# A change to a kernel

A Trainium2 kernel in raw Bass. Each change is traced through the code before it is run; then its result is given, and at the end why.

## The inputs

From the reference program:

~~~python
kernel_name = 'mk_sandwich_d4_jaxref_r8_53e42c'
~~~

The reference program's inputs, by name, type and shape:

~~~text
L0_attn_x: float32 [2, 1024, 512]
L0_attn_Wq: float32 [512, 16, 32]
L0_attn_bq: float32 [16, 32]
L0_attn_Wk: float32 [512, 16, 1]
L0_attn_bk: float32 [16, 1]
L0_attn_Wv: float32 [512, 16, 1]
L0_attn_bv: float32 [16, 1]
L0_ffn_gate_w: float32 [1792, 512]
L0_ffn_gate_su: float32 [1792, 4]
L0_ffn_gate_sv: float32 [4, 512]
L0_ffn_up_w: float32 [1792, 512]
L0_ffn_up_su: float32 [1792, 4]
L0_ffn_up_sv: float32 [4, 512]
L0_ffn_down_w: float32 [512, 1792]
L0_ffn_down_su: float32 [512, 4]
L0_ffn_down_sv: float32 [4, 1792]
L1_attn_Wqkv: float32 [512, 544]
L1_attn_Wo: float32 [512, 512]
L1_ffn_sign: float32 [512, 512]
L1_ffn_scale: float32 []
L2_attn_in_proj_w: float32 [10304, 512]
L2_attn_conv_weight: float32 [6144, 4]
L2_attn_conv_bias: float32 [6144]
L2_attn_dt_bias: float32 [64]
L2_attn_A_log: float32 [64]
L2_attn_D: float32 [64]
L2_attn_norm_weight: float32 [4096]
L2_attn_out_proj_w: float32 [512, 4096]
L2_ffn_scaling0: float32 [512]
L2_ffn_scaling2: float32 [512]
L2_ffn_scaling4: float32 [512]
L2_ffn_bias: float32 [512]
L2_ffn_w1_bits: int32 [512, 512]
L2_ffn_w3_bits: int32 [512, 512]
L3_attn_Wqkv: float32 [512, 384]
L3_attn_bqkv: float32 [384]
L3_attn_Wo: float32 [128, 512]
L3_attn_bo: float32 [512]
L3_ffn_gate_qweight: int32 [64, 1376]
L3_ffn_gate_scales: float16 [4, 1376]
L3_ffn_gate_zeros: int32 [4, 172]
L3_ffn_up_qweight: int32 [64, 1376]
L3_ffn_up_scales: float16 [4, 1376]
L3_ffn_up_zeros: int32 [4, 172]
L3_ffn_down_qweight: int32 [172, 512]
L3_ffn_down_scales: float16 [11, 512]
L3_ffn_down_zeros: int32 [11, 64]
~~~

## The kernel

This version passes the check below. Parts that the changes do not touch are left out, as marked.

~~~python
from contextlib import ExitStack, contextmanager
import numpy as np
import concourse.bass as bass
from concourse import mybir
F32 = mybir.dt.float32
F16 = mybir.dt.float16
I32 = mybir.dt.int32
ALU = mybir.AluOpType
ACT = mybir.ActivationFunctionType
AXX = mybir.AxisListType.X
ds = bass.ds
P = 128
# ... lines 13 to 15 left out
TPB = NT // NB
NG = 4
GT = NT // NG
GW = GT * P
C = 512
KT = C // P
EPS = 1e-5
WS = 64.0
ACTS = 64.0
H0, D0 = 32, 16
F0 = 1792 // P
RANK = 4
# ... lines 28 to 30 left out
    def add(self, n=1):
        self.off += n
# ... lines 33 to 37 left out
        self.eng, self.sem = eng, sem
# ... lines 39 to 59 left out
def build(nc, A, start=0, stop=8):
    yb = 1 if start == 0 else 0
    ctx = ExitStack()
    with ctx:
        def sb(name, shape, dt):
            return ctx.enter_context(nc.sbuf_tensor(name, shape, dt))
        def sem(name):
            return ctx.enter_context(nc.semaphore(name))
# ... lines 68 to 77 left out
        epsc = sb("epsc", [P, 8], F32)
# ... lines 79 to 103 left out
        x_sd = sem("x_sd")
# ... lines 105 to 108 left out
        xt_ok = sem("xt_ok")
        x_in = [sem(f"x_in{q}") for q in range(4)]
        x_out = sem("x_out")
        consts_ok = sem("consts_ok")
# ... lines 113 to 115 left out
        class Tail:
# ... lines 117 to 134 left out
            def act_y_norm(act, r, j, y):
                q = j % 2
                act.wait_ge(y_rs, r + 1)
                nc.scalar.activation(tmp[:, q, :], y, ACT.Identity, bias=rs[:, 0, q, 1:2],
                                     scale=rs[:, 0, q, 0:1]).then_inc(y_norm, 1)
# ... lines 140 to 163 left out
            def act_x_norm(act, n, t, j):
                q = j % 2
                act.wait_ge(x_rs, n + 1)
                nc.scalar.activation(xn[:, q, :], x[:, t, :], ACT.Identity, bias=rs[:, 1, q, 1:2],
                                     scale=rs[:, 1, q, 0:1]).then_inc(x_norm, 1)
# ... lines 169 to 177 left out
            def pe_x(pe, n, j, first=False):
                pe.wait_ge(x_norm, n + 1)
                if not first:
                    pe.wait_ge(xt_ok, n)
# ... lines 182 to 185 left out
            def act_hi(act, n, t):
                act.wait_ge(x_tr, n + 1)
                nc.scalar.activation(xt_hi[:, :, ds(t * P, P)], ps_t[:, :, :], ACT.Copy).then_inc(xt_h, 1)
            @staticmethod
            def dve_lo(dve, n, t):
                dve.wait_ge(xt_h, n + 1)
                nc.vector.tensor_tensor(xt_lo[:, :, ds(t * P, P)], ps_t[:, :, :], xt_hi[:, :, ds(t * P, P)],
                                        ALU.subtract).then_inc(xt_ok, 1)
# ... lines 194 to 264 left out
        FRONT = 136896
        w0q = carve(57344, [KT, D0, H0], F32)
        b0q = carve(65536, [D0, H0], F32)
        w0 = carve(FRONT, [KT, QKV0], F32)
        b0 = carve(FRONT + 768, [QKV0], F32)
        qkv0 = carve(FRONT + 960, [GT, QKV0], F32)
        lg0 = carve(FRONT + 1728, [GT, D0, D0], F32)
        pv0 = carve(FRONT + 5824, [GT, D0, D0], F32)
        mx0 = carve(FRONT + 9920, [GT, D0], F32)
        sm0 = carve(FRONT + 10176, [GT, D0], F32)
        o0 = carve(FRONT + 10432, [GT, D0], F32)
        sq0 = carve(FRONT + 10688, [GT, D0], F32)
        sc0 = carve(FRONT + 10944, [4, GT], F32)
# ... lines 278 to 281 left out
        rs0 = carve(FRONT + 15104, [2, 2, GT], F32)
        sd0 = carve(FRONT + 15168, [2, GT], F32)
        a0_in = sem("a0_in")
# ... lines 285 to 291 stand in the diff
        gh = carve(0, [KT, FW], F16)
        gl = carve(14336, [KT, FW], F16)
        uh = carve(2 * 14336, [KT, FW], F16)
        ul = carve(3 * 14336, [KT, FW], F16)
        dh = carve(4 * 14336, [F0, C], F16)
        dl = carve(5 * 14336, [F0, C], F16)
        hid_h = carve(86016, [F0, GW], F16)
        hid_l = carve(86016 + 14336, [F0, GW], F16)
# ... lines 300 to 306 stand in the diff
        fac_w = carve(86016, [FW], F32)
        fac_n = carve(93184, [3, C], F32)
        fac_wh = carve(133120, [FW], F16)
        fac_nh = carve(FRONT + 11776, [3, C], F16)
        QW = FW // 4
        chunks = []
        for c in range(4):
            for k in range(KT):
                for m, (h_, l_) in enumerate(((gh, gl), (uh, ul))):
                    chunks.append((m, k, slice(c * QW, (c + 1) * QW), h_[:, k, c * QW:(c + 1) * QW],
                                   l_[:, k, c * QW:(c + 1) * QW]))
        for f in range(F0):
            chunks.append((2, f, slice(0, C), dh[:, f, :], dl[:, f, :]))
        GATED1 = len(chunks) - F0
# ... lines 321 to 323 left out
        for kind, g in (("x0", 0), ("x0", 1), ("ln", 0), ("x0", 2), ("ln", 1), ("tail", 0), ("x0", 3), ("ln", 2), ("tail", 1),
                        ("ln", 3), ("tail", 2), ("tail", 3)):
            SEQ0 += [(kind, g * GT + j) for j in range(GT)]
        BATCH0 = [n for n in range(0, len(SEQ0), GT) if SEQ0[n][0] != "tail"]
        ATTN0 = ("qkv", "logits", "maxima", "weights", "means", "add")
# ... lines 329 to 369 stand in the diff
                    steps.append(("norm", n + j + 2))
# ... lines 371 to 398 stand in the diff
                steps.append(("hidden", g))
                chunk(len(chunks))
                steps += [("tile", g, j) for j in range(GT)]
# ... lines 402 to 404 left out
        w1_raw = [sem(f"w1_raw{q}") for q in range(RAW1)]
        w1_fac = sem("w1_fac")
        w1_made = sem("w1_made")
        w1_ps = sem("w1_ps")
        w1_eff = sem("w1_eff")
        w1_hi = sem("w1_hi")
        w1_lo = sem("w1_lo")
# ... lines 412 to 417 left out
        def pe_ffn(pe, s, F, gh, gl, uh, ul, dh, dl, hh, hl, w_ok, n_w, base, done=None, last_layer=False, n_down=None,
                   n_block=None):
            pe.wait_ge(w_ok, n_w)
            def group(g, carry=False):
                pe.wait_ge(xt_ok, g * GT + (NT * s + GT))
                cols = ds(g * GW, GW)
# ... lines 424 to 458 left out
        def act_ffn(act, s, F, hh, base, eps, sg, hd, y=y_psum, last_layer=False, before=None, beside=None):
            def group(g, carry=False):
                for f in range(F):
# ... lines 462 to 466 left out
                    nc.scalar.activation(sg[:, f % 2, :], ps_g[:, b, :], ACT.Silu, scale=1.0 / WS).then_inc(silu_ok, 1)
                    if f:
                        act.wait_ge(hid_ok, i)
                        nc.scalar.activation(hh[:, f - 1, :], hd[:, (f - 1) % 2, :], ACT.Copy).then_inc(hid_hi, 1)
# ... lines 471 to 475 left out
                nc.scalar.activation(hh[:, F - 1, :], hd[:, (F - 1) % 2, :], ACT.Copy).then_inc(hid_hi, 1)
# ... lines 477 to 483 left out
        def dve_ffn(dve, ch, s, F, hh, hl, base, sg, hd, y=y_psum, last_layer=False, beside=None):
            def group(g, carry=False):
                for f in range(F):
# ... lines 487 to 494 left out
                    if f:
                        dve.wait_ge(hid_hi, i)
                        nc.vector.tensor_tensor(hl[:, f - 1, :], hd[:, (f - 1) % 2, :], hh[:, f - 1, :],
                                                ALU.subtract).then_inc(hid_lo, 1)
# ... lines 499 to 503 left out
                nc.vector.tensor_tensor(hl[:, F - 1, :], hd[:, (F - 1) % 2, :], hh[:, F - 1, :],
                                        ALU.subtract).then_inc(hid_lo, 1)
# ... lines 506 to 514 left out
        QR = 3 * D2
# ... lines 516 to 626 left out
        def steps2():
            steps, r, rows, slot3 = [], 0, 0, -1
# ... lines 629 to 929 left out
        def arena_free(eng, layer):
            if layer > start:
                if layer == 1:
                    eng.wait_ge(xt_ok, 2 * NT)
# ... lines 934 to 937 left out
        def load_x(sp, q):
            xin = A["L0_attn_x"].rearrange("b (t p) c -> p (b t) c", p=P)
            sp.dma_start(x[:, q * 4:(q + 1) * 4, :], xin[:, q * 4:(q + 1) * 4, :]).then_inc(x_in[q], 16)
        def sp_l0_attn(sp):
            sp.dma_start(w0q, A["L0_attn_Wq"].rearrange("(k p) d h -> p k d h", p=P)).then_inc(a0_in, 16)
            sp.dma_start(w0[:, :, D0:2 * D0], A["L0_attn_Wk"].rearrange("(k p) d h -> p k (d h)", p=P)).then_inc(a0_in, 16)
            sp.dma_start(w0[:, :, 2 * D0:], A["L0_attn_Wv"].rearrange("(k p) d h -> p k (d h)", p=P)).then_inc(a0_in, 16)
            row = lambda n, w: A[n].rearrange("a b -> (a b)").rearrange("(o n) -> o n", o=1).broadcast_to([P, w])
            sp.dma_start(b0q.rearrange("p d h -> p (d h)"), row("L0_attn_bq", C)).then_inc(a0_in, 16)
            sp.dma_start(b0[:, D0:2 * D0], row("L0_attn_bk", D0)).then_inc(a0_in, 16)
# ... lines 948 to 964 stand in the diff
                name = ("gate_wT", "up_wT", "down_wT")[m]
                sp.dma_start(raw1[:, i % RAW1, 0:w], A[name][k * P:(k + 1) * P, cols]).then_inc(w1_raw[i % RAW1], 16)
        def sp_out(sp):
            xout = A["out"].rearrange("b (t p) c -> p (b t) c", p=P)
            for q in range(4):
                if stop > 1:
                    sp.wait_ge(x_new, (stop - start - yb - 1) * NT + (q + 1) * 4)
                else:
                    sp.wait_ge(xt_ok, 2 * NT)
# ... lines 974 to 979 stand in the diff
            for i, e in ((0, EPS), (1, EPS * (WS * ACTS) ** 2), (2, EPS * WS ** 2), (4, -0.5)):
                nc.gpsimd.memset(epsc[:, i:i + 1], float(e)).then_inc(consts_ok, 1)
        def pool_l0(pool):
            for what, n, *f in STEPS0:
                if what == "var":
                    b = BATCH0.index(n)
                    if b >= 2:
                        pool.wait_ge(x_norm, BATCH0[b - 2] + GT)
                    pool.wait_ge(x_mv, n + GT)
                    nc.gpsimd.tensor_tensor(rs0[:, b % 2, 0, :], sd0[:, b % 2, :], epsc[:, 4:5].broadcast_to([P, GT]),
                                            ALU.pow).then_inc(x_sd, GT)
                elif what == "means":
                    pool.wait_ge(a0_var, 2 * n + 1)
                    nc.gpsimd.tensor_tensor(sc0[:, 2, :], sc0[:, 1, :], epsc[:, 4:5].broadcast_to([P, GT]),
                                            ALU.pow).then_inc(a0_var, 1)
                elif what == "chunk":
                    if n < len(chunks):
                        w = chunks[n][2].stop - chunks[n][2].start
                        raw = raw1[:, n % RAW1, 0:w]
# ... lines 999 to 1016 stand in the diff
                    last.then_inc(x_tr, 1)
                elif what == "qkv":
# ... lines 1019 to 1025 stand in the diff
                            last = three(pe, psum[:, 7 if n else 2, j * QKV0:(j + 1) * QKV0], xt_hi[:, k, cols],
                                         xt_lo[:, k, cols], w0h[:, k, :], w0l[:, k, :], k == 0, k == KT - 1)
                    last.then_inc(a0_qkv, 1)
                elif what == "chunk":
                    for i in ((0, 1) if n == 0 else (n + 1,)):
                        if i < len(chunks):
# ... lines 1032 to 1034 left out
                elif what == "carry":
                    Tail.pe_x(pe, entry0("tail", n * GT + GT - 1), GT - 1)
                elif what == "tile":
# ... lines 1038 to 1042 left out
                    for f in range(F0):
                        if j == 0:
                            pe.wait_ge(hid_lo, g * F0 + f + 1)
                            if g == 0:
                                if f == 0:
                                    pe.wait_ge(w1_rk, len(chunks))
                                pe.wait_ge(w1_lo, GATED1 + f + 1)
# ... lines 1050 to 1054 left out
        def pe_l0_block(pe, what, g, f):
            i, cols, fc = g * F0 + f, slice(g * GW, (g + 1) * GW), slice(f * P, (f + 1) * P)
            bank = 2 * (f % 2) + (what == "up")
            high, low = (gh, gl) if what == "gate" else (uh, ul)
            if what == "gate":
                if f == 0:
                    pe.wait_ge(xt_ok, entry0("ln", g * GT) + GT)
                if f >= 2:
                    pe.wait_ge(hid_ok, i - 1)
                if g == 0:
                    pe.wait_ge(w1_lo, block1(f))
            for k in range(KT):
                last = three(pe, ps_g[:, bank, :], high[:, k, fc], low[:, k, fc], xt_hi[:, k, cols], xt_lo[:, k, cols],
                             k == 0, k == KT - 1)
            last.then_inc(gate_ready if what == "gate" else up_ready, 1)
        def rank(pe, i):
# ... lines 1071 to 1077 stand in the diff
                nc.tensor.matmul(ps_y[:, i % 2, 0:w], fac_nh[0:FR, m, k * P:(k + 1) * P], fac_wh[0:FR, cols],
                                 start=True, stop=True).then_inc(w1_ps, 1)
            else:
# ... lines 1081 to 1093 stand in the diff
                        act.wait_ge(x_tr, n - 1)
                    nc.scalar.activation(xn[:, n % 2, :], x[:, SEQ0[n][1], :], ACT.Identity, bias=rs0[:, b, 1, j:j + 1],
                                         scale=rs0[:, b, 0, j:j + 1]).then_inc(x_norm, 1)
                elif what == "hi":
                    i = SEQ0[n][1]
                    act.wait_ge(x_tr, n + 1)
                    nc.scalar.activation(xt_hi[:, :, ds(i * P, P)], psum[:, bank0(n), :].rearrange("p (k c) -> p k c", k=KT),
                                         ACT.Copy).then_inc(xt_h, 1)
                elif what == "qkv" and n == 0:
# ... lines 1103 to 1110 stand in the diff
                        act.wait_ge(w1_ps, n + 1)
                        if n >= 2:
# ... lines 1113 to 1123 stand in the diff
                    act.wait_ge(gate_ready, i + 1)
                    if f >= 2:
                        act.wait_ge(hid_ok, i - 1)
                    nc.scalar.activation(sg1[:, f % 2, :], ps_g[:, 2 * (f % 2), :], ACT.Silu, scale=1.0 / WS).then_inc(silu_ok, 1)
                elif what == "up":
                    if f[0]:
                        act_l0_high(act, n, f[0] - 1)
                    if n == 1 and f[0] in WITHIN2:
                        k = WITHIN2.index(f[0])
                        act.wait_ge(a2_in, 32 * (k // 2 + 1))
                        nc.scalar.activation(a2_wh[:, k, :], a2_raw[:, k % 2, :], ACT.Copy, scale=WS).then_inc(a2_whi, 1)
                elif what == "hidden":
                    act_l0_high(act, n, F0 - 1)
                elif what == "carry":
                    Tail.act_hi(act, entry0("tail", n * GT + GT - 1), n * GT + GT - 1)
                elif what == "tile":
                    j = f[0]
                    i = n * GT + j
                    e = entry0("tail", i)
# ... lines 1143 to 1145 left out
                    if j:
                        Tail.act_hi(act, e - 1, i - 1)
        def act_l0_high(act, g, f):
            act.wait_ge(hid_ok, g * F0 + f + 1)
# ... lines 1150 to 1159 stand in the diff
                                                   op0=ALU.mult, op1=ALU.subtract).then_inc(w1_made, 1)
                elif what == "stat":
                    kind, i = SEQ0[n]
                    b, j = BATCH0.index(n // GT * GT) % 2, n % GT
                    if j == 0:
                        if kind == "x0":
# ... lines 1166 to 1171 left out
                elif what == "var":
                    b = BATCH0.index(n) % 2
                    ch.wait(ch())
                    nc.vector.tensor_scalar(sd0[:, b, :], mv0[:, b, :, 1], 1.0, float(EPS), ALU.mult, ALU.add).then_inc(x_mv, GT)
                elif what == "scale":
# ... lines 1177 to 1179 left out
                                                   op0=ALU.mult, op1=ALU.mult).then_inc(x_rs, GT)
                elif what == "lo":
                    kind, i = SEQ0[n]
# ... lines 1183 to 1193 stand in the diff
                        nc.vector.scalar_tensor_tensor(out=w0l, in0=w0, scalar=WS, in1=w0h, op0=ALU.mult,
                                                       op1=ALU.subtract).then_inc(a0_w, 1)
                    dve.wait_ge(a0_qkv, n + 1)
                    psq = psum[:, 7 if n else 2, 0:GT * QKV0].rearrange("p (j w) -> p j w", j=GT)
                    ch.link(nc.vector.scalar_tensor_tensor(out=qkv0, in0=psq, scalar=1.0 / WS,
                                                           in1=b0.unsqueeze(1).broadcast_to([P, GT, QKV0]),
                                                           op0=ALU.mult, op1=ALU.add))
                    ch.mark(nc.vector.tensor_tensor(lg0, qkv0[:, :, 0:D0].unsqueeze(3).broadcast_to([P, GT, D0, D0]),
                                                    qkv0[:, :, D0:2 * D0].unsqueeze(2).broadcast_to([P, GT, D0, D0]),
                                                    ALU.mult))
                elif what == "logits":
                    ch.wait(ch())
                    ch.link(nc.vector.tensor_reduce(mx0, lg0, AXX, ALU.max))
# ... lines 1207 to 1213 stand in the diff
                elif what == "weights":
                    ch.wait(ch())
                    nc.vector.reciprocal(sm0, sm0)
                    ch.link(nc.vector.tensor_reduce(o0, pv0, AXX, ALU.add))
                    ch.link(nc.vector.tensor_tensor(o0, o0, sm0, ALU.mult))
                    ch.link(nc.vector.tensor_reduce(sc0[:, 0, :], o0, AXX, ALU.add))
                    ch.mark(nc.vector.tensor_scalar(sc0[:, 0, :], sc0[:, 0, :], 1.0 / D0, None, ALU.mult))
                elif what == "means":
                    ch.wait(ch())
                    ch.link(nc.vector.tensor_tensor(o0, o0, sc0[:, 0, :].unsqueeze(2).broadcast_to([P, GT, D0]),
                                                    ALU.subtract))
                    ch.link(nc.vector.tensor_tensor(sq0, o0, o0, ALU.mult))
                    ch.link(nc.vector.tensor_reduce(sc0[:, 3, :], sq0, AXX, ALU.add))
                    nc.vector.tensor_scalar(sc0[:, 1, :], sc0[:, 3, :], 1.0 / D0, float(EPS), ALU.mult,
# ... lines 1228 to 1235 left out
                elif what == "up":
# ... lines 1237 to 1246 left out
                    if g == 1 and f in WITHIN2:
                        k = WITHIN2.index(f)
                        dve.wait_ge(a2_whi, k + 1)
                        nc.vector.scalar_tensor_tensor(out=a2_wl[:, k, :], in0=a2_raw[:, k % 2, :], scalar=WS,
                                                       in1=a2_wh[:, k, :], op0=ALU.mult, op1=ALU.subtract).then_inc(a2_wlo, 1)
# ... lines 1252 to 1265 left out
        def dve_l0_low(dve, g, f):
            dve.wait_ge(hid_hi, g * F0 + f + 1)
            nc.vector.tensor_tensor(hid_l[:, f, :], hd1[:, f % 2, :], hid_h[:, f, :], ALU.subtract).then_inc(hid_lo, 1)
        def sp_l1_attn(sp):
            sp.wait_ge(w1_lo, len(chunks))
# ... lines 1271 to 1306 left out
        def k_rows(eng, r, b):
            eng.wait_ge(a2_md, r + 3)
            for rep, src in enumerate((a2_kh, a2_kl, a2_kh)):
                for half in range(2):
                    eng.dma_start(a2_ks[b][row_group(half, rep * D2, D2)], src[0:D2]).then_inc(a2_dma, 16)
        def q_rows(eng, r, gg, heads=range(8)):
            eng.wait_ge(a2_md, r + 3)
            for h in heads:
                for rep, src in enumerate((a2_qh, a2_qh, a2_ql)):
                    eng.dma_start(a2_qs[row_group(h // 4, rep * D2, D2), h % 4:H2 // 2:4, gg * GW:(gg + 1) * GW],
# ... lines 1317 to 1323 stand in the diff
                    pool.wait_ge(y_mv, p + (NT * (s - yb) + 1))
                    nc.gpsimd.tensor_tensor(rs[:, 0, q, 0:1], sd[:, 0, q:q + 1], epsc[:, 4:5], ALU.pow).then_inc(y_sd, 1)
                elif what == "x_sd":
# ... lines 1327 to 1331 left out
        def pe_l1_attn(pe):
            s = 2 - start
            pe.wait_ge(a2_wlo, KT)
            pe.wait_ge(xt_ok, NT * s + TPB)
            def key_unit(out, b, gg):
                cols = slice(b * (TPB * P) + gg * GW, b * (TPB * P) + (gg + 1) * GW)
# ... lines 1338 to 1348 left out
            def query_unit(out, b, gg, f):
                cols = slice(b * (TPB * P) + gg * GW, b * (TPB * P) + (gg + 1) * GW)
# ... lines 1351 to 1355 left out
            def max_unit(out, p, u):
# ... lines 1357 to 1363 left out
                rows = row_group(half, 0, QR + 2)
# ... lines 1365 to 1377 left out
            def score_unit(p, i):
# ... lines 1379 to 1383 left out
                rows = row_group(h4 % 2, 0, QR + 3)
# ... lines 1385 to 1403 left out
            for what, p, *u in STEPS2:
                if what == "ring":
# ... lines 1406 to 1410 left out
                    if RING2[p] == ("kp", 1, 0):
                        pe.wait_ge(xt_ok, NT * (s + 1))
# ... lines 1413 to 1436 left out
                elif what in ("heads0", "heads1"):
# ... lines 1438 to 1441 left out
                    else:
                        pe.wait_ge(xt_ok, NT * (s + 1) + p)
# ... lines 1444 to 1469 left out
        def act_l1_attn(act):
            s = 2 - start
            act.sem_inc(a2_e, 2)
            for what, p, *u in STEPS2:
                if what == "ring" and p == LAST1:
                    Tail.act_hi(act, NT * (s + 1) - 1, NT - 1)
                if what == "ring" and RING2[p] == ("vp", 0):
# ... lines 1477 to 1479 left out
                    nc.scalar.activation(a2_oh, a2_rwo, ACT.Copy, scale=WS).then_inc(a2_whi, 1)
                if what == "ring":
                    kind, *piece = RING2[p]
                    bank = psum[:, p % 3, :]
                    if kind == "kp":
# ... lines 1485 to 1488 left out
                        nc.scalar.activation(a2_kh[0:D2, gg * GW:(gg + 1) * GW], bank[0:D2, :], ACT.Copy,
                                             scale=1.0 / WS).then_inc(a2_khi, 1)
                    elif kind == "qp":
# ... lines 1492 to 1495 left out
                        nc.scalar.activation(a2_qh[:, f, :], bank, ACT.Copy, scale=0.25 / WS).then_inc(a2_qhi, 1)
                elif what == "row":
# ... lines 1498 to 1501 left out
                    nc.scalar.activation(a2_mt[0:H2], psum[0:H2, 3 + e % 3, 0:P], ACT.Copy, scale=-1.0).then_inc(a2_e, 1)
                elif what == "score":
# ... lines 1504 to 1510 left out
                    nc.scalar.activation(a2_ps[group % 3][:, u[0] % 4, :], psum[:, 3 + e % 3, :], ACT.Exp).then_inc(a2_e, 1)
                elif what == "evacuate":
# ... lines 1513 to 1516 left out
                    nc.scalar.activation(a2_ac[half], psum[:, 6, :], ACT.Copy).then_inc(a2_ev, 1)
                elif what == "turn_hi":
                    act.wait_ge(a2_tr, p + 1)
                    nc.scalar.activation(a2_ah.rearrange("p k c -> p (k c)"), ps_m, ACT.Copy,
                                         scale=ACTS).then_inc(a2_thi, 1)
# ... lines 1522 to 1526 left out
                elif what == "hi":
                    b, t = SEQ2[p]
                    act.wait_ge(x_tr, p + (NT * (s + 1) + 1))
                    nc.scalar.activation(xt_hi[:, :, ds((b * TPB + t) * P, P)], ps_m.rearrange("p (k c) -> p k c", k=KT),
                                         ACT.Copy).then_inc(xt_h, 1)
# ... lines 1532 to 1539 left out
        def dve_l1_attn(dve, ch):
# ... lines 1541 to 1548 left out
            for what, p, *u in STEPS2:
                if what == "ring" and p == LAST1:
                    Tail.dve_lo(dve, NT * (s + 1) - 1, NT - 1)
                if what == "ring":
# ... lines 1553 to 1561 left out
                    elif kind == "vp":
# ... lines 1563 to 1566 left out
                        if piece[0] == 0:
                            dve.wait_ge(a2_whi, KT + 1)
                            nc.vector.scalar_tensor_tensor(out=a2_ol, in0=a2_rwo, scalar=WS, in1=a2_oh, op0=ALU.mult,
                                                           op1=ALU.subtract).then_inc(a2_wlo, 1)
                    elif kind == "kp":
# ... lines 1572 to 1574 left out
                        nc.vector.scalar_tensor_tensor(out=a2_kl[0:D2, w], in0=bank[0:D2, :], scalar=1.0 / WS,
                                                       in1=a2_kh[0:D2, w], op0=ALU.mult,
                                                       op1=ALU.subtract).then_inc(a2_md, 1)
                    else:
# ... lines 1579 to 1581 left out
                        nc.vector.scalar_tensor_tensor(out=a2_ql[:, f, :], in0=bank, scalar=0.25 / WS, in1=a2_qh[:, f, :],
                                                       op0=ALU.mult, op1=ALU.subtract).then_inc(a2_md, 1)
# ... lines 1584 to 1596 left out
                elif what == "turn_lo":
                    dve.wait_ge(a2_thi, p + 1)
                    nc.vector.scalar_tensor_tensor(out=a2_al.rearrange("p k c -> p (k c)"), in0=ps_m, scalar=ACTS,
                                                   in1=a2_ah.rearrange("p k c -> p (k c)"), op0=ALU.mult,
                                                   op1=ALU.subtract).then_inc(a2_tlo, 1)
# ... lines 1602 to 1627 left out
                elif what == "lo":
                    i = SEQ2[p][0] * TPB + SEQ2[p][1]
                    dve.wait_ge(xt_h, p + (NT * (s + 1) + 1))
                    nc.vector.tensor_tensor(xt_lo[:, :, ds(i * P, P)], ps_m.rearrange("p (k c) -> p k c", k=KT),
                                            xt_hi[:, :, ds(i * P, P)], ALU.subtract).then_inc(xt_ok, 1)
# ... lines 1633 to 1640 left out
        def act_l1_weights(act):
            act.wait_ge(s3_in, 16)
            nc.scalar.activation(s3_h, s3_raw, ACT.Copy, scale=WS).then_inc(s3_w, 1)
# ... lines 1644 to 1646 left out
            nc.scalar.activation(s3_s[:, 2:3], s3_s[:, 1:2], ACT.Exp, scale=-1.0).then_inc(s3_sp, 1)
            act.wait_ge(s3_sp, 2)
            nc.scalar.activation(s3_s[:, 3:4], s3_s[:, 2:3], ACT.Ln, bias=1.0).then_inc(s3_sp, 1)
        def dve_l1_weights(dve):
            dve.wait_ge(s3_w, 1)
            nc.vector.scalar_tensor_tensor(out=s3_l, in0=s3_raw, scalar=WS, in1=s3_h, op0=ALU.mult,
                                           op1=ALU.subtract).then_inc(s3_w, 1)
# ... lines 1654 to 1681 left out
        def act_l1_ffn(act, t):
            for what, e in steps3(t):
# ... lines 1684 to 1690 left out
                elif what == "hi":
                    i = tile3(e)
                    act.wait_ge(x_tr, n + 1)
                    nc.scalar.activation(xt_hi[:, :, i * P:(i + 1) * P], psum[:, 2, :].rearrange("p (k c) -> p k c", k=KT),
                                         ACT.Copy).then_inc(xt_h, 1)
# ... lines 1696 to 1761 left out
        QI, QS = 2 * KT, 3 * KT
# ... lines 1763 to 1829 left out
        def act_piece(act, gi, j):
            act.wait_ge(m4_ri[j % 2], (gi * (QS // 2) + (j // 2 + (1 - 3 if j % 2 else 1 + 3))) * 16)
            q = j % QS
            if q < QI:
                v = nc.scalar.activation(m4_wh[:, q % KT, q // KT * SW:(q // KT + 1) * SW], m4_raw[:, j % 2, :], ACT.Copy,
                                         scale=WS)
            else:
                v = nc.scalar.activation(m4_wh[:, q - QI, IW:], m4_raw[:, j % 2, 0:C], ACT.Copy,
                                         scale=m4_nw[:, q - QI:q - QI + 1])
# ... lines 1839 to 1848 left out
        def act_first_piece(act, i):
            q = FIRST4[i]
            act.wait_ge(m4_ri[i // 7], 16 if i == 7 else 16 * (i + 1))
            nc.scalar.activation(m4_wh[:, q % KT, q // KT * SW:(q // KT + 1) * SW], m4_raw[:, i // 7, :], ACT.Copy,
                                 scale=WS).then_inc(m4_whi, 1)
# ... lines 1854 to 1959 left out
        def before(act, gi, x, q):
# ... lines 1961 to 2392 left out
        def chunk(pe, gi, j):
            n, tok = gi * CG + j, slice(j % 4 * P, (j % 4 + 1) * P)
            pe.wait_ge(m4_sk, n + 1)
            pe.wait_ge(m4_bk, n + 2)
            for i in range(4):
                last = nc.tensor.matmul(psum[:, 3, i * P:(i + 1) * P], m4_st[:, i * P:(i + 1) * P],
                                        m4_xc[j // 4 % 2][:, 1, tok], start=True, stop=True)
            last.then_inc(m4_ii, 1)
            pe.wait_ge(m4_mk, n + 2)
            pe.wait_ge(m4_x2, n * 2 + 1)
            pe.wait_ge(m4_yk, n + 1)
            for i in range(HG):
                e = i % 2
                last = nc.tensor.matmul(psum[e * PS:(e + 1) * PS, 2, (i // 2) * P:(i // 2 + 1) * P],
                                        m4_x12[:, i * PS:(i + 1) * PS], m4_e[j % 2][:, i, :], start=True, stop=True)
            last.then_inc(m4_ia, 1)
            pe.wait_ge(m4_x2, n * 2 + 2)
            nc.tensor.matmul(psum[:, 6, :], m4_bt, m4_x12[:, GF:], start=True, stop=True).then_inc(m4_sn, 1)
        def out_proj(pe, gi, j, after=None):
# ... lines 2412 to 2427 left out
        def late_steps():
# ... lines 2429 to 2433 left out
            planes = {u + 3: u for u in range(first)}
# ... lines 2435 to 2440 left out
            def weights(n):
# ... lines 2442 to 2560 left out
        def pool_late(pool, ch):
            less = {}
            pool.wait_ge(x_back, 32)
            for what, u, *f in STEPS5:
# ... lines 2565 to 2577 left out
                elif what == "w_part":
                    n = f[0]
                    cols, high, low = early7(u, n)
# ... lines 2581 to 2607 left out
        def act_late(act):
            for what, u, *f in STEPS5:
# ... lines 2610 to 2626 left out
                elif what == "h_hi":
# ... lines 2628 to 2631 left out
                    nc.scalar.activation(s5_hh[g % 2][:, f, :], psum[:, f % 2, :], ACT.Copy,
                                         scale=s5_s2[:, f:f + 1]).then_inc(s5_hhi, 1)
                elif what == "plain":
# ... lines 2635 to 2641 left out
                    nc.scalar.activation(a6_qk[:, f, :], psum[:, k_bank(g, f), :], ACT.Identity, bias=a6_b[:, f:f + 1],
                                         scale=1.0 / WS).then_inc(a6_pf, 1)
# ... lines 2644 to 2939 left out
        def part7(i):
            m, c, rows = pieces7[i]
            _, h_, l_, _ = mats7[m]
            n = rows * 8
            if m < 2:
                at, w = blocks7[c]
                wide = lambda t: t[:, 0:KT * w].rearrange("p (k n) -> p k n", k=KT)
# ... lines 2947 to 3014 left out
        def act_l3_ffn(act):
# ... lines 3016 to 3018 left out
            def to_f16(g):
                def go(j):
# ... lines 3021 to 3023 left out
                    nc.scalar.activation(y7[:, j % 2, :], ps_y[:, j % 2, :], ACT.Copy,
                                         scale=1.0 / (WS * ACTS)).then_inc(y_ready, 1)
# ... lines 3026 to 3093 left out
def constants():
# ... lines 3095 to 3097 left out
    hi = slope.astype(np.float16)
    lo = (slope - hi.astype(np.float32)).astype(np.float16)
# ... lines 3100 to 3138 left out
def lay_out(i):
    t = lambda a: np.ascontiguousarray(np.asarray(a).T)
    cols = lambda a: np.ascontiguousarray(np.asarray(a).reshape(-1, P).T)
# ... lines 3142 to 3164 left out
    A = {k: nc.dram_tensor(k, a.shape, mybir.dt.from_np(a.dtype), kind="ExternalInput").ap()
         for k, a in arrays.items()}
# ... lines 3167 to 3169 left out
~~~

## The check

Each version is built for the chip and then run in the instruction-level simulator with its race detector on. The run must end, and the outputs must be finite and agree with the reference within bounds. A version can fail by a data race, a semaphore race, a deadlock, NaN or inf, wrong values, a read of memory that it has not written, or a refusal by the build. The simulator fills memory that was never written with NaN and refuses most reads of bytes that still belong to an earlier tile.

## Change 1, to the kernel above

~~~diff
--- before.py
+++ after.py
@@ -285,7 +285,6 @@
         a0_w = sem("a0_w")
         a0_qkv = sem("a0_qkv")
         a0_lg = sem("a0_lg")
-        a0_ex = sem("a0_ex")
         a0_var = sem("a0_var")
         x_sd0 = sem("a0_x")
         FW = F0 * P
@@ -300,7 +299,7 @@
         SCR = 114688
         sg1 = carve(SCR, [2, GW], F32)
         hd1 = carve(SCR + 4096, [2, GW], F32)
-        RAW1 = 3
+        RAW1 = 4
         raw1 = carve(SCR + 8192, [RAW1, C], F32)
         rank1 = tmp
         FR = 76
@@ -329,41 +328,43 @@
         def entry0(kind, i):
             return SEQ0.index((kind, i))
         def bank0(n):
-            return 6 + n % 2 if n < 2 * GT else 6
+            return 6 + n % 2 if n < 3 * GT else 6
         def steps0():
             steps, made = [], 0
             def chunk(n=1):
                 nonlocal made
                 for _ in range(n):
-                    if made <= len(chunks):
+                    if made < len(chunks) + 2:
                         steps.append(("chunk", made))
                         made += 1
             def planes(n):
                 return [("tr", n), ("hi", n), ("lo", n)]
-            n = entry0("x0", 0)
-            steps.append(("factors", 0))
-            steps += [("stat", n + j) for j in range(GT)] + [("var", n)]
-            chunk(2)
-            steps += [("scale", n), ("norm", n), ("norm", n + 1)]
+            n, m = entry0("x0", 0), entry0("x0", GT)
+            steps += [("stat", n + j) for j in range(GT)] + [("var", n), ("scale", n), ("norm", n), ("norm", n + 1), ("factors", 0)]
             for j in range(GT):
                 steps += planes(n + j)
                 if j + 2 < GT:
                     steps.append(("norm", n + j + 2))
+                if j == 0:
+                    steps.append(("w0", 0))
+                elif j < 3:
+                    steps.append(("stat", m + j - 1))
                 chunk()
-            m = entry0("x0", GT)
             steps.append(("qkv", 0))
-            steps += [("stat", m), ("stat", m + 1)]
+            chunk()
+            steps += [("logits", 0), ("stat", m + 2), ("stat", m + 3), ("var", m)]
+            chunk()
+            steps += [("maxima", 0), ("scale", m), ("norm", m), ("norm", m + 1)]
+            chunk()
+            steps += [("weights", 0), *planes(m), ("norm", m + 2)]
+            chunk()
+            steps += [("means", 0), *planes(m + 1), ("norm", m + 3), ("add", 0)]
             chunk(2)
-            steps += [("logits", 0), ("stat", m + 2), ("stat", m + 3), ("var", m), ("maxima", 0), ("scale", m), ("weights", 0)]
-            chunk(2)
-            steps += [("norm", m), ("norm", m + 1), *planes(m), ("means", 0)]
-            chunk(2)
-            steps += [("norm", m + 2), *planes(m + 1), ("add", 0)]
-            chunk()
             n = entry0("ln", 0)
             steps += [("stat", n + j) for j in range(GT)] + [("var", n)]
             chunk()
-            steps += [("norm", m + 3), *planes(m + 2), *planes(m + 3), ("scale", n), ("norm", n), ("norm", n + 1)]
+            steps += [*planes(m + 2), *planes(m + 3), ("scale", n), ("norm", n), ("norm", n + 1)]
+            chunk()
             for j in range(GT):
                 steps += planes(n + j)
                 if j + 2 < GT:
@@ -371,28 +372,26 @@
                 if j % 2:
                     chunk()
             for g in range(NG):
-                before, after = {}, {}
-                add = lambda where, f, *what: where.setdefault(f, []).extend(what)
+                after = {}
+                add = lambda f, *what: after.setdefault(f, []).extend(what)
                 def batch(n, f):
-                    add(after, f, *[("stat", n + j) for j in range(GT)], ("var", n))
-                    add(after, f + 1, ("scale", n), ("norm", n), ("norm", n + 1))
+                    add(f, *[("stat", n + j) for j in range(GT)], ("var", n))
+                    add(f + 1, ("scale", n), ("norm", n), ("norm", n + 1))
                     for j in range(GT):
-                        add(before, f + 2 + j, ("tr", n + j))
-                        add(after, f + 2 + j, ("hi", n + j), ("lo", n + j))
+                        add(f + 2 + j, ("tr", n + j))
+                        add(f + 3 + j, ("hi", n + j), ("lo", n + j))
                         if j + 2 < GT:
-                            add(after, f + 2 + j, ("norm", n + j + 2))
+                            add(f + 3 + j, ("norm", n + j + 2))
+                if g + 2 < NG:
+                    batch(entry0("x0", (g + 2) * GT), 0)
                 if g + 1 < NG:
-                    add(after, 1, ("qkv", g + 1))
-                    for q, part in enumerate(ATTN0[1:]):
-                        add(after, 2 + q, (part, g + 1))
-                    batch(entry0("ln", (g + 1) * GT), 8)
-                if g + 2 < NG:
-                    batch(entry0("x0", (g + 2) * GT), 2)
+                    for q, part in enumerate(ATTN0):
+                        add(1 + q, (part, g + 1))
+                    batch(entry0("ln", (g + 1) * GT), 7)
                 for f in range(F0):
                     steps.append(("gate", g, f))
                     if g and f == 1:
                         steps.append(("carry", g - 1))
-                    steps.extend(before.get(f, []))
                     steps.append(("up", g, f))
                     chunk(2)
                     steps.extend(after.get(f, []))
@@ -948,17 +947,11 @@
             sp.dma_start(b0[:, 2 * D0:], row("L0_attn_bv", D0)).then_inc(a0_in, 16)
         def sp_l0(sp):
             load_x(sp, 0)
-            sp.wait_ge(w1_made, 2)
-            for m, (wide, narrow) in enumerate((("gate_suT", "gate_sv"), ("up_suT", "up_sv"), ("down_sv", "down_suT"))):
-                for part in range(3):
-                    rows = slice(32 * part + RANK * m, 32 * part + RANK * (m + 1))
-                    sp.dma_start(fac_w[rows, :], A[wide]).then_inc(w1_fac, 16)
-                    sp.dma_start(fac_n[rows, m, :], A[narrow]).then_inc(w1_fac, 16)
+            sp_l0_attn(sp)
+            load_x(sp, 1)
             for i, (m, k, cols, _, _) in enumerate(chunks):
-                if i == 2:
-                    sp_l0_attn(sp)
-                if i in (4, 10, 16):
-                    load_x(sp, 1 + (i - 4) // 6)
+                if i in (12, 20):
+                    load_x(sp, 2 + (i - 12) // 8)
                 if i >= RAW1:
                     sp.wait_ge(w1_lo, i - RAW1 + 1)
                 w = cols.stop - cols.start
@@ -974,6 +967,7 @@
                 sp.dma_start(xout[:, q * 4:(q + 1) * 4, :], x[:, q * 4:(q + 1) * 4, :]).then_inc(x_out, 16)
             sp.wait_ge(x_out, 64)
         def pool_consts(pool, ch):
+            nc.gpsimd.memset(fac_n[0:FR], 0.0).then_inc(consts_ok, 1)
             ch.link(nc.gpsimd.memset(ident[:, :], 0.0))
             nc.gpsimd.affine_select(out=ident[:, :], in_=ident[:, :], compare_op=ALU.not_equal, fill=1.0, base=0,
                                     pattern=[[-1, P]], channel_multiplier=1).then_inc(consts_ok, 1)
@@ -999,18 +993,18 @@
                         pool.wait_ge(w1_rk, n + 1)
                         pool.wait_ge(w1_raw[n % RAW1], 16 * (n // RAW1 + 1))
                         nc.gpsimd.tensor_tensor(raw, rank1[:, n % 2, 0:w], raw, ALU.mult).then_inc(w1_eff, 1)
-                    if n:
-                        m, k, cols, h_, l_ = chunks[n - 1]
+                    if n >= 2:
+                        m, k, cols, h_, l_ = chunks[n - 2]
                         w = cols.stop - cols.start
-                        pool.wait_ge(w1_hi, n)
-                        nc.gpsimd.tensor_tensor(l_, raw1[:, (n - 1) % RAW1, 0:w], h_, ALU.subtract).then_inc(w1_lo, 1)
+                        pool.wait_ge(w1_hi, n - 1)
+                        nc.gpsimd.tensor_tensor(l_, raw1[:, (n - 2) % RAW1, 0:w], h_, ALU.subtract).then_inc(w1_lo, 1)
         def pe_l0(pe):
-            pe.wait_ge(consts_ok, 5)
+            pe.wait_ge(consts_ok, 6)
             for what, n, *f in STEPS0:
                 if what == "tr":
                     pe.wait_ge(x_norm, n + 1)
                     if n >= 2:
-                        pe.wait_ge(xt_ok, n - 1 if n < 2 * GT else n)
+                        pe.wait_ge(xt_ok, n - 1 if n < 3 * GT else n)
                     for k in range(KT):
                         last = nc.tensor.transpose(psum[:, bank0(n), k * P:(k + 1) * P], xn[:, n % 2, k * P:(k + 1) * P],
                                                    ident[:, :])
@@ -1019,7 +1013,7 @@
                     if n == 0:
                         pe.wait_ge(a0_w, 4)
                     pe.wait_ge(xt_ok, entry0("x0", n * GT) + GT)
-                    pe.wait_ge(a0_lg, n + 1)
+                    pe.wait_ge(a0_lg, 2 * n + 1)
                     for j in range(GT):
                         for k in range(KT):
                             cols = slice(n * GW + j * P, n * GW + (j + 1) * P)
@@ -1071,7 +1065,7 @@
             m, k, cols, _, _ = chunks[i]
             w = cols.stop - cols.start
             if i == 0:
-                pe.wait_ge(w1_made, 6)
+                pe.wait_ge(w1_made, 5)
             if i >= 2:
                 pe.wait_ge(w1_rk, i - 1)
             if m < 2:
@@ -1081,13 +1075,18 @@
                 nc.tensor.matmul(ps_y[:, i % 2, 0:w], fac_wh[0:FR, k * P:(k + 1) * P], fac_nh[0:FR, 2, :],
                                  start=True, stop=True).then_inc(w1_ps, 1)
         def act_l0(act):
-            act.wait_ge(consts_ok, 5)
+            act.wait_ge(w1_made, 1)
+            act.wait_ge(consts_ok, 6)
+            for m, (wide, narrow) in enumerate((("gate_suT", "gate_sv"), ("up_suT", "up_sv"), ("down_sv", "down_suT"))):
+                for part in range(3):
+                    rows = slice(32 * part + RANK * m, 32 * part + RANK * (m + 1))
+                    act.dma_start(fac_w[rows, :], A[wide]).then_inc(w1_fac, 16)
+                    act.dma_start(fac_n[rows, m, :], A[narrow]).then_inc(w1_fac, 16)
+            act.wait_ge(w1_fac, 18 * 16)
+            nc.scalar.activation(fac_wh[0:FR, :], fac_w[0:FR, :], ACT.Copy, scale=WS).then_inc(w1_made, 1)
+            nc.scalar.activation(fac_nh[0:FR], fac_n[0:FR], ACT.Copy, scale=WS).then_inc(w1_made, 1)
             for what, n, *f in STEPS0:
-                if what == "factors":
-                    act.wait_ge(w1_fac, 18 * 16)
-                    nc.scalar.activation(fac_wh[0:FR, :], fac_w[0:FR, :], ACT.Copy, scale=WS).then_inc(w1_made, 1)
-                    nc.scalar.activation(fac_nh[0:FR], fac_n[0:FR], ACT.Copy, scale=WS).then_inc(w1_made, 1)
-                elif what == "norm":
+                if what == "norm":
                     b, j = BATCH0.index(n // GT * GT) % 2, n % GT
                     act.wait_ge(x_rs, n // GT * GT + GT)
                     if n >= 2:
@@ -1103,8 +1102,8 @@
                     act.wait_ge(a0_w, 2)
                     nc.scalar.activation(w0h, w0, ACT.Copy, scale=WS).then_inc(a0_w, 1)
                 elif what == "logits":
-                    act.wait_ge(a0_lg, n + 2)
-                    nc.scalar.activation(lg0, lg0, ACT.Exp, scale=float(D0) ** -0.5).then_inc(a0_ex, 1)
+                    act.wait_ge(a0_lg, 2 * n + 2)
+                    nc.scalar.activation(lg0, lg0, ACT.Exp, scale=float(D0) ** -0.5).then_inc(a0_lg, 1)
                 elif what == "chunk":
                     if n < len(chunks):
                         w = chunks[n][2].stop - chunks[n][2].start
@@ -1113,11 +1112,11 @@
                             act.wait_ge(w1_eff, n - 1)
                         nc.scalar.activation(rank1[:, n % 2, 0:w], ps_y[:, n % 2, 0:w], ACT.Copy,
                                              scale=1.0 / WS).then_inc(w1_rk, 1)
-                    if n:
-                        m, k, cols, h_, l_ = chunks[n - 1]
+                    if n >= 2:
+                        m, k, cols, h_, l_ = chunks[n - 2]
                         w = cols.stop - cols.start
-                        act.wait_ge(w1_eff, n)
-                        nc.scalar.activation(h_, raw1[:, (n - 1) % RAW1, 0:w], ACT.Copy).then_inc(w1_hi, 1)
+                        act.wait_ge(w1_eff, n - 1)
+                        nc.scalar.activation(h_, raw1[:, (n - 2) % RAW1, 0:w], ACT.Copy).then_inc(w1_hi, 1)
                 elif what == "gate":
                     g, f = n, f[0]
                     i = g * F0 + f
@@ -1150,10 +1149,9 @@
             nc.scalar.activation(hid_h[:, f, :], hd1[:, f % 2, :], ACT.Copy).then_inc(hid_hi, 1)
         def dve_l0(dve, ch):
             nc.vector.memset(fac_w[0:FR, :], 0.0).then_inc(w1_made, 1)
-            nc.vector.memset(fac_n[0:FR], 0.0).then_inc(w1_made, 1)
             for what, n, *f in STEPS0:
                 if what == "factors":
-                    dve.wait_ge(w1_made, 4)
+                    dve.wait_ge(w1_made, 3)
                     nc.vector.scalar_tensor_tensor(out=fac_wh[64:FR, :], in0=fac_w[64:FR, :], scalar=WS, in1=fac_wh[64:FR, :],
                                                    op0=ALU.mult, op1=ALU.subtract).then_inc(w1_made, 1)
                     nc.vector.scalar_tensor_tensor(out=fac_nh[32:44], in0=fac_n[32:44], scalar=WS, in1=fac_nh[32:44],
@@ -1183,11 +1181,11 @@
                     dve.wait_ge(xt_h, n + 1)
                     nc.vector.tensor_tensor(xt_lo[:, :, ds(i * P, P)], psum[:, bank0(n), :].rearrange("p (k c) -> p k c", k=KT),
                                             xt_hi[:, :, ds(i * P, P)], ALU.subtract).then_inc(xt_ok, 1)
-                    if n == 0:
-                        dve.wait_ge(a0_in, 96)
-                        nc.vector.tensor_reduce(w0[:, :, 0:D0], w0q, AXX, ALU.add).then_inc(a0_w, 1)
-                        nc.vector.tensor_reduce(b0[:, 0:D0], b0q, AXX, ALU.add).then_inc(a0_w, 1)
-                        nc.vector.memset(sc0, 0.0).then_inc(a0_lg, 1)
+                elif what == "w0":
+                    dve.wait_ge(a0_in, 96)
+                    nc.vector.tensor_reduce(w0[:, :, 0:D0], w0q, AXX, ALU.add).then_inc(a0_w, 1)
+                    nc.vector.tensor_reduce(b0[:, 0:D0], b0q, AXX, ALU.add).then_inc(a0_w, 1)
+                    nc.vector.memset(sc0, 0.0).then_inc(a0_lg, 1)
                 elif what == "qkv":
                     if n == 0:
                         dve.wait_ge(a0_w, 3)
@@ -1207,7 +1205,7 @@
                     nc.vector.tensor_tensor(lg0, lg0, mx0.unsqueeze(3).broadcast_to([P, GT, D0, D0]),
                                             ALU.subtract).then_inc(a0_lg, 1)
                 elif what == "maxima":
-                    dve.wait_ge(a0_ex, n + 1)
+                    dve.wait_ge(a0_lg, 2 * n + 3)
                     nc.vector.tensor_tensor(pv0, lg0, qkv0[:, :, 2 * D0:].unsqueeze(2).broadcast_to([P, GT, D0, D0]),
                                             ALU.mult)
                     ch.mark(nc.vector.tensor_reduce(sm0, lg0, AXX, ALU.add))
@@ -1317,7 +1315,7 @@
                                  src[h * D2:(h + 1) * D2]).then_inc(a2_dma, 16)
         def pool_l1_attn(pool):
             s = 2 - start
-            pool.wait_ge(consts_ok, 5)
+            pool.wait_ge(consts_ok, 6)
             for what, p, *u in STEPS2:
                 if what == "y_sd":
                     q = p % 2
~~~

### Trace

1. The hunks in order.
- `a0_ex` goes, and its increment moves onto `a0_lg`.
- `RAW1` goes from 3 to 4: `raw1`, the `w1_raw` list and the SP waits.
- `bank0` alternates PSUM banks 6/7 up to n < 12; the `xt_ok` wait in `tr` follows.
- `steps0` is reordered: a new `("w0", 0)`, chunk steps up to `len(chunks) + 2`, no `before` lists, the x0 batch at f=0, the ln batch at f=7.
- SP: the factor loads leave, `sp_l0_attn` and `load_x(sp, 1)` come first, and loads 2 and 3 are at i = 12, 20.
- Pool: a memset of `fac_n` on `consts_ok`; the low part is taken two chunks late.
- PE: `consts_ok` 6, `a0_lg` 2n+1, `w1_made` 5.
- ACT: issues 18 factor DMAs, converts them before the loop, takes the high part two chunks late.
- DVE: one memset less, `w1_made` 3, a `w0` step, `a0_lg` 2n+3.
- `pool_l1_attn`: `consts_ok` 6.

2. `raw1` starts at 114688+8192 = 122880 and now takes 4·2048 bytes, ending at 131072. `fac_wh` starts at 133120 and ends at 136704, below `FRONT` = 136896. No printed carve starts in 129024..131072. Carves in the omitted lines cannot be checked. One semaphore leaves (`a0_ex`) and one arrives (`w1_raw3`).

3. Raw slot reuse. SP loads chunk i into slot i%4 after `w1_lo` ≥ i-3, so the low part of chunk i-4 is done. For i=4 that is 1. Pool waits `w1_raw[n % 4]` for 16·(n//4+1), and a slot never has two DMAs in flight. Could this cycle with the later low part? eff of chunk n needs raw n, which needs the low part of chunk n-4, made in step n-2. It closes, as step n-2 precedes step n on Pool.

4. The chunk pipeline. In step n ACT writes rank n, then waits `w1_eff` n-1 (the eff of chunk n-2, step n-2 on Pool) and writes its high part, giving `w1_hi` n-1. Pool in step n does eff n, then waits `w1_hi` n-1. In step 2 these values are 1 and 1. The last step is 47: high and low of chunk 45, `w1_lo` 46. `if made < len(chunks) + 2` with 32+14 = 46 chunks gives steps 0..47, so the down wait `GATED1+f+1` = 46 is reached. The rank buffer `rank1` is rewritten only after `w1_eff` ≥ n-1, so its reader n-2 is done. PE rank i waits `w1_rk` i-1, so bank i%2 is evacuated.

5. Do the gate blocks get their weights before PE waits on them? Steps before the g loop: 4 in the x0 loop, then 1 after `qkv`, 1, 1, 1, 2, 1, 1, and 2 in the ln loop: 14. Before gate (0,f) there are 14+2f steps and 12+2f low parts. Columns of f=0 need 8; f=3 crosses 448 and needs 16 against 18; f=7 needs 24 against 26; f=10 crosses 1344 and needs 32 against 32. The body of `block1` is left out, but by the geometry the count suffices, exactly at f=10. Step 33 precedes gate (0,10) on every engine, so there is no cycle.

6. Factors. DVE memset of `fac_w` gives `w1_made` 1. Pool memset of `fac_n[0:FR]` gives `consts_ok` 1, then ident and four epsc memsets reach 6. ACT waits both before its DMAs, so zeroing precedes the loads. It waits 18·16 = 288, the full sum, which the Trainium skill's DMA page treats as the point where all data landed. Two activations give 2 and 3; DVE waits 3, and its two operations give 5; PE waits 5. ACT may issue plain DMAs by the same page. Does `fac_n` at 93184..99328 meet `hid_h` at 86016..100352? `hid_h` is written after a gate, far behind the conversions. Pool writing 76 SBUF partitions from 0 is legal.

7. Do the reordered starts block? ACT waits for the factors before any norm; the sources are SP-free DMAs and memsets at the heads of DVE and Pool. DVE waits `w1_made` 3 after `scale` 0, and ACT reaches 3 without DVE beyond its memset. No cycle.

8. `a0_lg`. `w0` memset gives 1. Group 0: DVE subtract 2, ACT exp 3, maxima waits 3. Group 1: PE waits 3, DVE gives 4, ACT waits 4 and gives 5, DVE waits 5. Group 3: PE 7, DVE 8, ACT 9. Can two increments meet one wait? Each next increment needs the preceding one: the DVE subtract of n+1 follows DVE's wait 2n+3. It closes. PE's 2n+1 also implies that DVE has read the preceding qkv bank.

9. The `w0` step follows `lo` of tile 0. DVE waits `a0_in` 96 (six DMAs), sets `a0_w` 1 and 2; ACT's qkv waits 2 and gives 3; DVE waits 3 and gives 4; PE waits 4. `w0q` at 57344 overlaps `dh`, but chunk 32 is written by ACT after that wait.

10. PSUM banks. `tr` n < 12 uses bank 6+n%2 and waits `xt_ok` n-1, meaning tile n-2, the previous user, is finished. n=11 uses bank 7; n=12 uses bank 6 and waits 12. Is bank 7 still being read when PE writes `qkv` 1 there? Its own wait is only `xt_ok` 8. However PE has passed gate (0,0), which waits `entry0("ln", 0) + GT` = 12. That covers hi and lo of tile 11. `qkv` 0 keeps bank 2.

11. Tile order. For g=0: x0 tiles 12..15 have tr at f=2..5 and lo at f=3..6; attention parts sit at f=1..6, with `add` at 6; ln tiles 16..19 have stat at 7, tr at 9..12, lo at 10..13. All lie within 14 values of f. In the list of f=3 come hi 12, lo 12, norm 14, tr 13: norm 14 waits `x_tr` 13 and tr 13 waits `xt_ok` 13, both produced earlier. For g=1, stats of tile 24 now precede `carry` of tile 23, but `scale` and norm 24 come after it. Norm 25 overwrites slot 1 after `x_tr` 24, the carry transpose. In g=2 carry is tile 35 and ln starts at 36. The stat waits in the omitted lines cannot be seen.

12. Early x0 batch 4: norm 4 waits `x_rs` 8 and `x_tr` 3; norm 7 waits `x_tr` 6 after tr 5. Pool var 8 waits `x_norm` 4 before reusing `rs0` slot 0, and var 24 waits 16. `load_x` 2 is reached after `w1_lo` 8, available by step 9; load 3 after 16, before g=1. Pool `means` 0 follows chunk 7, which needs raw 7 and so `w1_lo` 4 from step 5. No cycle.

13. `tmp` is reused by the tail after the final `w1_eff` wait of 46 on ACT. Counts and buffers all close. The riskiest new access is bank 7 by tile 11 against `qkv` 1, closed by `pe.wait_ge(xt_ok, entry0("ln", g * GT) + GT)`. What remains is an omitted carve or wait. The forecast is a pass.

Verdict before the run: it passes the check (chance of passing: 88 in 100).

### Result

The version failed with a data race.

~~~text
RaceCondition: Single-core race (core 0)
READ(epsc) without proper synchronization with prior op WRITE(epsc) which is Pool instruction #12, but this READ is only synchronized with Pool instructions through #6.
Prior Instruction I-666 :  PL Memset out=[dt.float32@epsc_set+4:[[8, 128], [1, 1]]] mode=Const constant=3204448256  update:S[consts_ok]++1
Current Instruction I-668 :  PL TensorTensor out=[dt.float32@arena_set+38000:[[38100, 128], [1, 4]]] in=[dt.float32@arena_set+38016:[[38100, 128], [1, 4]], dt.float32@epsc_set+4:[[8, 128], [0, 4]]] op=AluOpType.pow  update:S[x_sd]+=4
~~~

## Trying a fix

The message sets Pool's read of `epsc` column 4 against Pool's own memset of -0.5 there, I-666, instruction #12; the reader, I-668, has proven Pool complete only through #6. Its increment of 4 on `x_sd` and its `rs0` output mark the first `("var", n)`, batch 0. `pool_l0` never waits on `consts_ok`. Before the change `("factors", 0)` stood first: DVE waited `w1_made` 4, which needed ACT's conversions behind `consts_ok` 5, so `x_mv` brought that ordering to Pool. Now `("factors", 0)` follows `var`, and `x_mv` carries no such proof. A repair must order the pow after all constants. A wait for 6 at the head of `pool_l0` also covers `means`, leaves the new order intact, and matches `pool_l1_attn`.

~~~diff
--- before.py
+++ after.py
@@ -975,4 +975,5 @@
                 nc.gpsimd.memset(epsc[:, i:i + 1], float(e)).then_inc(consts_ok, 1)
         def pool_l0(pool):
+            pool.wait_ge(consts_ok, 6)
             for what, n, *f in STEPS0:
                 if what == "var":
~~~

The six increments are the `fac_n` memset, the `affine_select` and four `epsc` memsets, all issued by Pool before this loop, so the wait can neither starve nor close a cycle. Every later `epsc` read on Pool then follows the completed writes. The wait adds no storage. The remaining risk is a second fault hidden behind this early stop: a carve over the fourth `raw1` slot, or another left-out wait that leaned on the old order. A pass is more likely than not. Chance of passing: 80 in 100.

The patched version passed the check.

The pass confirms that a wait for six on `consts_ok` closes the reported pair and that no second fault showed in the simulator; the patched version was not run on a chip. It cures the fault: the wait counts the `epsc` writes themselves. Nothing of the change is given up. The call that runs `pool_consts` before `pool_l0` is left out, but the message puts I-666 before I-668 on Pool. That `x_mv` carries no proof of the `epsc` writes also depends on the left-out lines of `stat`; the message bears it out. The printed code shows no other place to mend.

## Why change 1 failed

The rule that decides the case is the message's: Pool's program order does not order a read behind an earlier Pool write, so a wait or an explicit drain has to reach that write's completion.

The Trainium skill's GPSIMD page describes the hazard for partitions that another core wrote. Here both operands start at partition 0 and span 128, so each core reads its own bytes; harm on a chip is unclear.

The trace in hindsight. Step 7 is true as far as it goes, but it stopped short. It noted "DVE waits `w1_made` 3 after `scale` 0" but tested the move only for a cycle, and never asked what else that wait had ordered. Step 6 listed the `epsc` memsets as increments and followed them to ACT only. No step took `epsc[:, 4:5]` as an operand of the `pow` in `var` and looked for the wait between its writer and its reader.

The printed code gave reason to look: `pool_consts` writes `epsc`, and `pool_l0` reads it with only `x_mv` before the first read.

Step 13 is false where it says "What remains is an omitted carve or wait": the writer and the reader of this pair are both printed. It named bank 7 as the riskiest access, which missed this pair. The recounts of the chunk steps (48, in step 4), the low parts before each gate (step 5) and the `a0_lg` values (step 8) hold. The patched version leaves all three as they were.

To carry over. When a step containing a wait moves later or its block changes place, list everything that wait ordered through other engines, and recheck each operand so ordered for a wait that still reaches the write, including one that an earlier instruction of the same engine wrote, such as Pool's constants here.
